# Layer-2 source expansion: division of PSUM evacuation between ScalarE and VectorE, its semaphores, and the operand of the group-end comparison

A Trainium2 kernel in raw Bass, reviewed for correctness before it was run.

## The reference

~~~python
import numpy as np
import jax
import jax.numpy as jnp
def _softmax(x, axis=-1):
    return jax.nn.softmax(x, axis=axis)
def _gelu(x):
    return jax.nn.gelu(x, approximate=True)
def _silu(x):
    return jax.nn.silu(x)
def _sigmoid(x):
    return jax.nn.sigmoid(x)
def _layernorm(x, axis=-1, eps=1e-05):
    m = jnp.mean(x, axis=axis, keepdims=True)
    v = jnp.var(x, axis=axis, keepdims=True)
    return (x - m) / jnp.sqrt(v + eps)
def _scatter_add(tgt, idx, src, axis=0):
    return tgt.at[idx].add(src)
def _segment_sum(src, seg, n):
    return jax.ops.segment_sum(src, seg, n)
kernel_name = 'mk_gnn_preln_d4_gnn_r8_81ebe8'
def setup_inputs(seed: int=0):
    np.random.seed(seed)
    _w = jnp.asarray
    def _rec_inputs():
        import jax
        import jax.numpy as jnp
        _gk = jax.random.key(seed)
        x = -0.000202 + 1 * jax.random.normal(jax.random.fold_in(_gk, 1), (12500, 64), jnp.float32)
        _s = jax.random.randint(jax.random.fold_in(_gk, 2), (100000,), 0, 12500, jnp.int32)
        _d = jax.random.randint(jax.random.fold_in(_gk, 3), (100000,), 0, 12500, jnp.int32)
        _loop = jnp.arange(12500, dtype=jnp.int32)
        src = jnp.concatenate([_s, _d, _loop])
        dst = jnp.concatenate([_d, _s, _loop])
        _o = jnp.argsort(dst, stable=True)
        src = src[_o]
        dst = dst[_o]
        edge_attr_64 = -5.16925e-05 + 1.00005 * jax.random.normal(jax.random.fold_in(_gk, 13), (212500, 64), jnp.float32)
        edge_weight = jax.random.uniform(jax.random.fold_in(_gk, 15), (212500,), jnp.float32, 0.0, 1)
        return (x, src, dst, edge_attr_64, edge_weight)
    x, src, dst, edge_attr_64, edge_weight = _rec_inputs()
    def _L0_gnn_setup():
        import jax, jax.numpy as jnp
        import numpy as np
        N = 12500
        E = 200000
        IN_F = 64
        OUT_F = 64
        BN_EPS = 1e-05
        def _t_o_inv_perm(n):
            idx = np.arange(n)
            p = idx * 4 % n + idx * 4 // n
            inv = np.empty(n, dtype=np.int64)
            inv[p] = idx
            return (p, inv)
        def make_hamilton(weight):
            r, i, j, k = jnp.split(weight, 4, axis=1)
            hamilton = jnp.concatenate([jnp.concatenate([r, -i, -j, -k], axis=1), jnp.concatenate([i, r, -k, j], axis=1), jnp.concatenate([j, k, r, -i], axis=1), jnp.concatenate([k, -j, i, r], axis=1)], axis=0)
            return hamilton
        key = jax.random.key(seed)
        ks = jax.random.split(key, 5)
        x = jax.random.normal(ks[0], (N, IN_F), dtype=jnp.float32)
        edge_row = jax.random.randint(ks[1], (E,), 0, N, dtype=jnp.int64)
        edge_col = jax.random.randint(ks[2], (E,), 0, N, dtype=jnp.int64)
        edge_val = jax.random.uniform(ks[3], (E,), dtype=jnp.float32)
        stdv = np.sqrt(6.0 / (IN_F // 4 + OUT_F))
        weight = jax.random.uniform(ks[4], (IN_F // 4, OUT_F), minval=-stdv, maxval=stdv, dtype=jnp.float32)
        gamma = jnp.ones((OUT_F,), dtype=jnp.float32)
        beta = jnp.zeros((OUT_F,), dtype=jnp.float32)
        return {'x': x, 'edge_row': edge_row, 'edge_col': edge_col, 'edge_val': edge_val, 'weight': weight, 'gamma': gamma, 'beta': beta}
    _L0_gnn_all = _L0_gnn_setup()
    _L0_gnn_in = {k: v for k, v in _L0_gnn_all.items() if k in ('weight', 'gamma', 'beta')}
    del _L0_gnn_all
    def _L1_gnn_setup():
        import jax, jax.numpy as jnp
        import numpy as np
        N_NODES = 12500
        N_EDGES = 156250
        D_IN = 64
        D_OUT = 64
        key = jax.random.key(seed)
        k1, k2, k3, k4 = jax.random.split(key, 4)
        features = jax.random.normal(k1, (N_NODES, D_IN), dtype=jnp.float32)
        limit = float(np.sqrt(6.0 / (D_IN + D_OUT)))
        weight = jax.random.uniform(k2, (D_IN, D_OUT), minval=-limit, maxval=limit, dtype=jnp.float32)
        bias = jnp.zeros((D_OUT,), dtype=jnp.float32)
        src = jax.random.randint(k3, (N_EDGES,), 0, N_NODES, dtype=jnp.int32)
        dst = jax.random.randint(k4, (N_EDGES,), 0, N_NODES, dtype=jnp.int32)
        return {'features': features, 'weight': weight, 'bias': bias, 'src': src, 'dst': dst, 'n_nodes': N_NODES}
    _L1_gnn_all = _L1_gnn_setup()
    _L1_gnn_in = {k: v for k, v in _L1_gnn_all.items() if k in ('weight', 'bias')}
    del _L1_gnn_all
    def _L2_gnn_setup():
        import jax, jax.numpy as jnp
        import numpy as np
        N_NODES = 12500
        N_EDGES = 200000
        D = 64
        key = jax.random.key(seed)
        ks = jax.random.split(key, 7)
        x = jax.random.normal(ks[0], (N_NODES, D), dtype=jnp.float32)
        edge_index = jax.random.randint(ks[1], (2, N_EDGES), 0, N_NODES, dtype=jnp.int64)
        edge_attr = jax.random.normal(ks[2], (N_EDGES, D), dtype=jnp.float32)
        s = 1.0 / np.sqrt(D)
        W1 = jax.random.normal(ks[3], (D, D), dtype=jnp.float32) * s
        b1 = jnp.zeros((D,), dtype=jnp.float32)
        W2 = jax.random.normal(ks[4], (D, D), dtype=jnp.float32) * s
        b2 = jnp.zeros((D,), dtype=jnp.float32)
        return {'x': x, 'edge_index': edge_index, 'edge_attr': edge_attr, 'W1': W1, 'b1': b1, 'W2': W2, 'b2': b2}
    _L2_gnn_all = _L2_gnn_setup()
    _L2_gnn_in = {k: v for k, v in _L2_gnn_all.items() if k in ('W1', 'b1', 'W2', 'b2')}
    del _L2_gnn_all
    def _L3_gnn_setup():
        import jax, jax.numpy as jnp
        import numpy as np
        EPS = 1e-05
        def _bn(h, g, b):
            m = h.mean(axis=0)
            v = ((h - m) ** 2).mean(axis=0)
            return (h - m) * jax.lax.rsqrt(v + EPS) * g + b
        key = jax.random.key(seed)
        ks = jax.random.split(key, 12)
        N, E, G = (6250, 100000, 16)
        Dn = De = Du = Dout = 64
        x = jax.random.normal(ks[0], (N, Dn), jnp.float32)
        edge_index = jax.random.randint(ks[1], (2, E), 0, N, jnp.int64)
        edge_attr = jax.random.normal(ks[2], (E, De), jnp.float32)
        u = jax.random.normal(ks[3], (G, Du), jnp.float32)
        batch = jnp.sort(jax.random.randint(ks[4], (N,), 0, G, jnp.int64))
        s = lambda k, i, o: jax.random.normal(k, (i, o), jnp.float32) * (1.0 / np.sqrt(i))
        return {'x': x, 'edge_index': edge_index, 'edge_attr': edge_attr, 'u': u, 'batch': batch, 'W1a': s(ks[5], Dn + De, Dout), 'g1a': jnp.ones((Dout,)), 'b1a': jnp.zeros((Dout,)), 'W1b': s(ks[6], Dout, Dout), 'g1b': jnp.ones((Dout,)), 'b1b': jnp.zeros((Dout,)), 'W2a': s(ks[7], Dn + Dout + Du, Dout), 'g2a': jnp.ones((Dout,)), 'b2a': jnp.zeros((Dout,)), 'W2b': s(ks[8], Dout, Dout), 'g2b': jnp.ones((Dout,)), 'b2b': jnp.zeros((Dout,))}
    _L3_gnn_all = _L3_gnn_setup()
    _L3_gnn_in = {k: v for k, v in _L3_gnn_all.items() if k in ('u', 'W1a', 'g1a', 'b1a', 'W1b', 'g1b', 'b1b', 'W2a', 'g2a', 'b2a', 'W2b', 'g2b', 'b2b')}
    del _L3_gnn_all
    return {'x': x, 'src': src, 'dst': dst, 'edge_attr_64': edge_attr_64, 'edge_weight': edge_weight, 'L0_gnn_weight': _L0_gnn_in['weight'], 'L0_gnn_gamma': _L0_gnn_in['gamma'], 'L0_gnn_beta': _L0_gnn_in['beta'], 'L1_gnn_weight': _L1_gnn_in['weight'], 'L1_gnn_bias': _L1_gnn_in['bias'], 'L2_gnn_W1': _L2_gnn_in['W1'], 'L2_gnn_b1': _L2_gnn_in['b1'], 'L2_gnn_W2': _L2_gnn_in['W2'], 'L2_gnn_b2': _L2_gnn_in['b2'], 'L3_gnn_u': _L3_gnn_in['u'], 'L3_gnn_W1a': _L3_gnn_in['W1a'], 'L3_gnn_g1a': _L3_gnn_in['g1a'], 'L3_gnn_b1a': _L3_gnn_in['b1a'], 'L3_gnn_W1b': _L3_gnn_in['W1b'], 'L3_gnn_g1b': _L3_gnn_in['g1b'], 'L3_gnn_b1b': _L3_gnn_in['b1b'], 'L3_gnn_W2a': _L3_gnn_in['W2a'], 'L3_gnn_g2a': _L3_gnn_in['g2a'], 'L3_gnn_b2a': _L3_gnn_in['b2a'], 'L3_gnn_W2b': _L3_gnn_in['W2b'], 'L3_gnn_g2b': _L3_gnn_in['g2b'], 'L3_gnn_b2b': _L3_gnn_in['b2b']}
def reference(x, src, dst, edge_attr_64, edge_weight, L0_gnn_weight, L0_gnn_gamma, L0_gnn_beta, L1_gnn_weight, L1_gnn_bias, L2_gnn_W1, L2_gnn_b1, L2_gnn_W2, L2_gnn_b2, L3_gnn_u, L3_gnn_W1a, L3_gnn_g1a, L3_gnn_b1a, L3_gnn_W1b, L3_gnn_g1b, L3_gnn_b1b, L3_gnn_W2a, L3_gnn_g2a, L3_gnn_b2a, L3_gnn_W2b, L3_gnn_g2b, L3_gnn_b2b):
    import jax
    import jax.numpy as jnp
    def _L0_gnn_ref(x, edge_row, edge_col, edge_val, weight, gamma, beta):
        import jax, jax.numpy as jnp
        import numpy as np
        N = 12500
        E = 200000
        IN_F = 64
        OUT_F = 64
        BN_EPS = 1e-05
        def _t_o_inv_perm(n):
            idx = np.arange(n)
            p = idx * 4 % n + idx * 4 // n
            inv = np.empty(n, dtype=np.int64)
            inv[p] = idx
            return (p, inv)
        def make_hamilton(weight):
            r, i, j, k = jnp.split(weight, 4, axis=1)
            hamilton = jnp.concatenate([jnp.concatenate([r, -i, -j, -k], axis=1), jnp.concatenate([i, r, -k, j], axis=1), jnp.concatenate([j, k, r, -i], axis=1), jnp.concatenate([k, -j, i, r], axis=1)], axis=0)
            return hamilton
        n_in = x.shape[1]
        n_out = weight.shape[1]
        hamilton = make_hamilton(weight)
        _, inv_in = _t_o_inv_perm(n_in)
        _, inv_out = _t_o_inv_perm(n_out)
        hamilton = hamilton[inv_in][:, inv_out]
        support = x @ hamilton
        msg = edge_val[:, None] * support[edge_col]
        out = jax.ops.segment_sum(msg, edge_row, num_segments=x.shape[0])
        mean = jnp.mean(out, axis=0)
        var = jnp.mean((out - mean) ** 2, axis=0)
        y = gamma * (out - mean) * jax.lax.rsqrt(var + BN_EPS) + beta
        return jnp.tanh(y)
    def _L1_gnn_ref(features, weight, bias, src, dst, n_nodes):
        import jax, jax.numpy as jnp
        import numpy as np
        N_NODES = 12500
        N_EDGES = 156250
        D_IN = 64
        D_OUT = 64
        ones_e = jnp.ones(src.shape[0], dtype=features.dtype)
        deg_out = jnp.maximum(jax.ops.segment_sum(ones_e, src, num_segments=n_nodes), 1.0)
        deg_in = jnp.maximum(jax.ops.segment_sum(ones_e, dst, num_segments=n_nodes), 1.0)
        h = features * (deg_out ** (-0.5))[:, None] @ weight
        rst = jax.ops.segment_sum(h[src], dst, num_segments=n_nodes)
        rst = rst * (deg_in ** (-0.5))[:, None] + bias
        return rst
    def _L2_gnn_ref(x, edge_index, edge_attr, W1, b1, W2, b2):
        import jax, jax.numpy as jnp
        import numpy as np
        N_NODES = 12500
        N_EDGES = 200000
        D = 64
        src = edge_index[0]
        dst = edge_index[1]
        msg = jax.nn.relu(x[src] + edge_attr)
        agg = jax.ops.segment_sum(msg, dst, num_segments=x.shape[0])
        h = x + agg
        h = jax.nn.relu(h @ W1 + b1)
        return h @ W2 + b2
    def _L3_gnn_ref(x, edge_index, edge_attr, u, batch, W1a, g1a, b1a, W1b, g1b, b1b, W2a, g2a, b2a, W2b, g2b, b2b):
        import jax, jax.numpy as jnp
        import numpy as np
        EPS = 1e-05
        def _bn(h, g, b):
            m = h.mean(axis=0)
            v = ((h - m) ** 2).mean(axis=0)
            return (h - m) * jax.lax.rsqrt(v + EPS) * g + b
        N = x.shape[0]
        row, col = (edge_index[0], edge_index[1])
        h = jnp.concatenate([x[col], edge_attr], axis=1)
        h = jax.nn.relu(_bn(h @ W1a, g1a, b1a))
        h = _bn(h @ W1b, g1b, b1b)
        seg = jax.ops.segment_sum(h, row, num_segments=N)
        cnt = jax.ops.segment_sum(jnp.ones((h.shape[0],), h.dtype), row, num_segments=N)
        agg = seg / jnp.maximum(cnt, 1.0)[:, None]
        h2 = jnp.concatenate([x, agg, u[batch]], axis=1)
        h2 = jax.nn.relu(_bn(h2 @ W2a, g2a, b2a))
        return _bn(h2 @ W2b, g2b, b2b)
    edge_index = jnp.stack([src, dst])
    batch0 = jnp.zeros((12500,), jnp.int32)
    h = jnp.maximum(_layernorm(x, axis=-1), 0.0)
    x = x + _L0_gnn_ref(h, src, dst, edge_weight, L0_gnn_weight, L0_gnn_gamma, L0_gnn_beta)
    h = jnp.maximum(_layernorm(x, axis=-1), 0.0)
    x = x + _L1_gnn_ref(h, L1_gnn_weight, L1_gnn_bias, src, dst, 12500)
    h = jnp.maximum(_layernorm(x, axis=-1), 0.0)
    x = x + _L2_gnn_ref(h, edge_index, edge_attr_64, L2_gnn_W1, L2_gnn_b1, L2_gnn_W2, L2_gnn_b2)
    h = jnp.maximum(_layernorm(x, axis=-1), 0.0)
    x = x + _L3_gnn_ref(h, edge_index, edge_attr_64, L3_gnn_u, batch0, L3_gnn_W1a, L3_gnn_g1a, L3_gnn_b1a, L3_gnn_W1b, L3_gnn_g1b, L3_gnn_b1b, L3_gnn_W2a, L3_gnn_g2a, L3_gnn_b2a, L3_gnn_W2b, L3_gnn_g2b, L3_gnn_b2b)
    return x
_drawn_inputs = setup_inputs
def setup_inputs(seed=0):
    import zlib
    import numpy as np
    out = dict(_drawn_inputs(seed))
    spreads = {'L0_gnn_gamma': (1.0, 0.6),
     'L0_gnn_beta': (0.0, 0.1),
     'L1_gnn_bias': (0.0, 0.1),
     'L2_gnn_b1': (0.0, 0.8),
     'L2_gnn_b2': (0.0, 0.718),
     'L3_gnn_g1a': (1.0, 0.6),
     'L3_gnn_b1a': (0.0, 0.8),
     'L3_gnn_g1b': (1.0, 0.6),
     'L3_gnn_b1b': (0.0, 0.8),
     'L3_gnn_g2a': (1.0, 0.6),
     'L3_gnn_b2a': (0.0, 0.8),
     'L3_gnn_g2b': (1.0, 0.6),
     'L3_gnn_b2b': (0.0, 0.753)}
    factors = {'L3_gnn_u': 8.0}
    for name, (base, spread) in spreads.items():
        noise = np.random.default_rng([zlib.crc32(name.encode()), seed]).standard_normal(out[name].shape)
        drawn = base * np.exp(spread * noise) if base else spread * noise
        out[name] = jnp.asarray(drawn.astype(out[name].dtype))
    for name, factor in factors.items():
        out[name] = (out[name] * factor).astype(out[name].dtype)
    return out
~~~

## The kernel before

This version passed the check below.

Parts that the change does not touch are left out, as marked.

~~~python
from contextlib import ExitStack
import concourse.bass as bass
from concourse import mybir
F32 = mybir.dt.float32
BF16 = mybir.dt.bfloat16
I32 = mybir.dt.int32
I16 = mybir.dt.int16
ALU = mybir.AluOpType
ACT = mybir.ActivationFunctionType
AX = mybir.AxisListType.X
ENG = mybir.EngineType
P = 128
N = 12500
E = 212500
D = 64
NB = -(-N // P)
NP = NB * P
LAST = N - (NB - 1) * P
NT = -(-E // P)
VALID = E - (NT - 1) * P
CH = 16
RING = 128
CHUNKS = RING // CH
UNIT = RING
TP = -(-NT // UNIT) * UNIT
ROUNDS = TP // UNIT
PAD = NP
LAG = 96
KS = TP + LAG
assert NT + NB - 1 <= KS
KC = -(-KS // P)
TS = 1760
GRAN = 4
assert TS * P >= E + (GRAN - 1) * NB + NB * (P - 1) and TS % 160 == 0
TRASH = TS * P
TSS = TS + -(-(TP * P - E) // P)
KT = -(-TS // P)
LEAST = -(-E // P)
GROUPS_D = 576
assert GROUPS_D * P * GRAN >= E + (GRAN - 1) * NB * NB + GRAN * NB * (P - 1)
TD = GROUPS_D * GRAN
TSX = -(-TS // P) * P
BLANK_ROW = TS * P
AIMED = 660
KD = -(-AIMED // P)
PARTS = 3 * D
# ... lines 47 to 50 left out
BODY_D = 24
BODIES_D = GROUPS_D // GRAN // BODY_D
GRAM_TILES = 12
TARGET_BANKS = 7
GRAM_TP = GROUPS_D // GRAN * GRAM_TILES
ROWS_N = GRAM_TP * P
assert ROWS_N >= E + (GRAN - 1) * NB + 2 * GRAN * P
ROWA = D + 1
BODY = 160
BODIES = TS // BODY
CB = 8
DEEP = 5
NOWHERE = NP - 1
LOW = 1e30
TAIL = 32
LOADS = 48
SLACK = 32
EARLY = SLACK - 4
PAIRS_EARLY = 56
BANK_COUNT = 8
BANK = 512
SPARE = NB + 2
BUCKETS = NB + 1
RW = D + 1
REC_LANE, REC_DST, REC_HID, REC_ATTR = RW, RW + 1, RW + 2, RW + 2 + D
REC = REC_ATTR + D
FIRST = RW + 2
SB = 16
Q = NB // 2
GP = 7
GROUPS = Q // GP
EPS = 1e-5
ACT_BUCKETS = 60
SHRUNK = 1 - 2.0 ** -17
BOTH = 2 * SPARE * RW
EXT = 3644
NODE = NB * RW
ARENA = 31104
SCRATCH = 4 * P + 2 * P + 2 * SPARE + 4 * SPARE
WEIGHTS = ("hamilton", "l1", "l2a", "l2b", "l3_h", "l3_b", "l3_x", "l3_agg", "l3_out")
VECTORS = ("gamma", "beta", "l2_b1", "l2_b2", "l3_u", "g2a", "b2a", "g2b", "b2b", "scale", "shift")
ROWS = ("l1_bias", "g1a", "b1a", "g1b", "b1b")
class Memory:
    pass
SERIAL = []
def new_semaphore(nc, name):
    SERIAL.append(name)
    return nc.alloc_semaphore(name=f"{name}_{len(SERIAL)}")
def sems(nc, *names):
    return {n: new_semaphore(nc, n) for n in names}
def ring(nc, name, n):
    return [new_semaphore(nc, f"{name}{i}_") for i in range(n)]
def node_rows(ap, lo, hi):
    return ap[lo * P:hi * P, :].rearrange("(b p) f -> p b f", p=P)
def allocate(nc, ctx):
    def sb(name, shape, dt=F32):
        return ctx.enter_context(nc.sbuf_tensor(name, shape, dt))
    def dram(name, shape, dt=F32):
        return nc.dram_tensor(name, shape, dt).ap()
# ... lines 110 to 247 left out
    m.banks = ctx.enter_context(nc.psum_tensor("banks", [P, 8 * 512], F32))
# ... lines 249 to 300 left out
def plan_edges(nc, m, a):
    with ExitStack() as ctx:
# ... lines 303 to 305 left out
        sb = lambda name, shape, dt=F32: ctx.enter_context(nc.sbuf_tensor(name, shape, dt))
# ... lines 307 to 542 left out
BANKS = ((0, 4), (4, GP))
# ... lines 544 to 672 left out
def ahead(k, n):
    return k + 1 + n
def group(nc, engine, plan, row, k, most):
    return run_values(nc, engine, plan[32 * row:32 * row + 1, bass.ds(k, 8)], most)
def scatter_by_source(nc, m, a):
    with ExitStack() as ctx:
# ... lines 679 to 692 left out
        QUAD = 4
# ... lines 694 to 737 left out
        def _(dve):
# ... lines 739 to 750 left out
            def beats(i, first, ranks):
# ... lines 752 to 764 left out
                def aim(c):
# ... lines 766 to 772 left out
                    v.tensor_scalar(tile, whole, 7, None, ALU.arith_shift_right).then_inc(s["moved"], 1)
                    dve.wait_ge(s["row"], i * quads + c * (CH // QUAD) + PAIRS_EARLY)
                    dve.wait_ge(s["moved"], turn + 3)
                    v.scalar_tensor_tensor(m.idx[:, to:to + CH], lane, float(TSS), tile, ALU.mult, ALU.add).then_inc(s["idx"], 1)
# ... lines 777 to 812 left out
        def _(pe):
# ... lines 814 to 830 left out
            def beats(i, first, with_pairs):
                blocks = {}
                for j in range(first, RING):
# ... lines 834 to 842 left out
                    if with_pairs and j % QUAD == 2:
                        n, c = j // QUAD, j // CH
                        if j < CH * c + QUAD:
                            pe.wait_ge(attr_in[c % 2], i * (8 * CHUNKS) + c // 2 * 16 + 16)
                        pe.wait_ge(s["row"], i * quads + n - 1 + PAIRS_EARLY)
                        for e in range(QUAD // 2):
                            pair = (QUAD // 2 * n + e) % (CH // 2)
# ... lines 850 to 861 left out
        def _(act):
            a_ = nc.scalar
            act.sem_inc(s["row"], PAIRS_EARLY)
            def compare(i, n):
                for e in range(QUAD):
                    t = i * RING + QUAD * n + e
                    a_.activation(m.below[:, (QUAD * n + e) % 8, 0:BUCKETS], m.base16[:, 0:BUCKETS], ACT.Sign,
                                  bias=m.pack[:, bass.ds(t, 1), 1], scale=-SHRUNK).then_inc(s["below"], 1)
            def quad(i, first=False, last=False):
                for n in range(quads):
                    j, q = QUAD * n, i * quads + n
# ... lines 873 to 888 left out
                    a_.activation(out[:, slot:slot + QUAD, REC_HID:REC_HID + D],
                                  m.psum[bank_of(n)][:, 0:QUAD * D].rearrange("p (s f) -> p s f", f=D), ACT.Copy).then_inc(s["row"], 1)
                    act.wait_ge(s["scaled"], q + 1)
                    a_.activation(z, m.zero[:, 0:1].to_broadcast([P, QUAD * D]), ACT.Copy).then_inc(s["cleared"], 1)
            for b in range(NB):
                if b % 8 == 0:
# ... lines 895 to 903 left out
        def _(pool):
            pool.wait_ge(s["filled"], 16 * NB)
            with pool.Fori(0, ROUNDS) as i:
                for j in range(RING):
# ... lines 908 to 911 left out
                    if j % QUAD == 0:
                        pool.wait_ge(s["row"], i * quads + j // QUAD + 1 + PAIRS_EARLY)
                        settle(pool)
                    nc.gpsimd.indirect_dma_start(m.sorted, bass.IndirectOffsetOnAxis(ap=m.idx[:, j % (4 * CH):j % (4 * CH) + 1], axis=0),
# ... lines 916 to 919 left out
def sum_by_source(nc, m, sums):
    with ExitStack() as ctx:
# ... lines 922 to 937 left out
        def _(sp):
            with sp.Fori(0, BODIES) as i:
                for c in range(chunks):
                    n = i * chunks + c
                    sp.wait_ge(s["summed"], n * SB + SB)
                    settle(sp)
                    sp.dma_start(rings[:, 0, tiles(c), :], records[:, bass.ds(n * SB, SB), 0:FIRST]).then_inc(rec_in[c % DEEP], 16)
# ... lines 945 to 949 left out
        def _(dve):
# ... lines 951 to 953 left out
            v.memset(m.dst_sorted[:, TS:TSX], float(NOWHERE))
            v.tensor_copy(m.numbers16[:, :, :], m.iota_row[:, :].unsqueeze(2).to_broadcast([P, P, CB])).then_inc(s["blank"], 1)
            v.sem_inc(s["rest"], 1)
            dve.wait_ge(s["blank"], 2)
            v.sem_inc(s["evacuated"], BANK_COUNT)
            with dve.Fori(0, BODIES) as i:
                for c in range(chunks):
                    n = i * chunks + c
                    dve.wait_ge(rec_in[c % DEEP], arrived(i, c))
                    dve.wait_ge(s["summed"], n * SB + SB)
                    lanes = m.lanes_sorted[:, bass.ds(n * SB, SB)]
                    v.tensor_copy(lanes.unsqueeze(2), rings[:, 0, tiles(c), REC_LANE:REC_LANE + 1]).then_inc(s["lanes"], 1)
# ... lines 966 to 976 left out
        def _(pe):
            pe.sem_inc(s["summed"], early)
            with pe.Fori(0, BODIES) as i:
                for c in range(chunks):
                    n = i * chunks + c
                    for half in range(SB // CB):
# ... lines 983 to 989 left out
                        for j in range(CB):
                            parts = upper[:, :, c % DEEP * SB + half * CB + j, 0:RW, 1]
                            to = m.banks[:, bass.ds(banks[j], width)].rearrange("p (n f) -> p n f", n=3)
                            nc.tensor.matmul(to, m.onehot16[:, c % DEEP, half, :, j], parts,
                                             start=False, stop=False, skip_group_check=True).then_inc(s["summed"], 1)
        @block.scalar
        def _(act):
            a = nc.scalar
            act.sem_inc(s["whole"], BANK_COUNT)
            for b in range(NB):
                if b % 8 == 0:
                    ends = bounded_values(nc, ENG.Activation, m.tiles_upto[0:1, b:min(b + 8, NB)], TS)
                act.wait_ge(s["summed"], ends[b % 8] + early)
                act.wait_ge(s["whole"], b + 1)
                settle(act)
                a.activation(m.part_sums[:, b % BANK_COUNT, :], m.banks[:, bank_of(b)], ACT.Copy).then_inc(s["copied"], 1)
                act.wait_ge(s["copied"], b + 1)
                a.activation(m.banks[:, bank_of(b)], m.zero[:, 0:1].to_broadcast([P, width]), ACT.Copy).then_inc(s["evacuated"], 1)
        @block.gpsimd
        def _(pool):
# ... lines 1010 to 1019 left out
def plan_targets(nc, m):
    with ExitStack() as ctx:
        s = sems(nc, "made", "turned", "numbers", "stored", "back", "clear", "known", "picked", "chosen")
        sb = lambda name, shape, dt=F32: ctx.enter_context(nc.sbuf_tensor(name, shape, dt))
# ... lines 1024 to 1146 left out
def split_parts(nc, m, with_lanes):
    with ExitStack() as ctx:
# ... lines 1149 to 1154 left out
        QUAD = BANK
# ... lines 1156 to 1167 left out
        def _(act):
            a = nc.scalar
            for n, rows in enumerate(halves):
                a.activation(part(0, rows), work[:, rows, :], ACT.Copy).then_inc(s["high"], 1)
            for n, rows in enumerate(halves):
                act.wait_ge(s["rest"], n + 1)
                a.activation(part(1, rows), rest[:, rows, :], ACT.Copy).then_inc(s["middle"], 1)
            if with_lanes:
                for n in range(0, TSX, QUAD):
                    act.wait_ge(s["lanes"], n // QUAD + 1)
                    size = min(QUAD, TSX - n)
                    a.activation(lane_rows[:, n:n + size], m.psum[n // QUAD][:, 0:size], ACT.Copy).then_inc(s["lanes_out"], 1)
        if with_lanes:
            @block.tensor
            def _(pe):
                for n in range(0, TSX, P):
                    done = nc.tensor.matmul(m.psum[n // QUAD][:, n % QUAD:n % QUAD + P], m.lanes_sorted[:, n:n + P], m.ident16[:, :],
                                            start=True, stop=True)
                    if (n + P) % QUAD == 0 or n + P == TSX:
                        done.then_inc(s["lanes"], 1)
            @block.sync
            def _(sp):
                sp.wait_ge(s["lanes_out"], -(-TSX // QUAD))
                sp.dma_start(m.lanes_dram.rearrange("(k t p) -> t k p", t=P, p=P), lane_rows.rearrange("t (k p) -> t k p", p=P)
                             ).then_inc(s["stored"], 16)
                sp.wait_ge(s["stored"], 16)
def expand_by_source(nc, m, layer):
    with ExitStack() as ctx:
        s = sems(nc, "blank", "turned", "expanded", "put_act", "put_dve", "dst", "summed", "added", "row", "reached", "found", "taken", "zeros")
        lanes_in = ring(nc, "lanes_in", 5)
        attr_in = ring(nc, "attr_in", 5)
        stored = ring(nc, "stored", 5)
        block = ctx.enter_context(nc.Block())
        chunks = BODY // SB
        assert chunks % 5 == 0 and chunks % 2 == 0
        records = m.sorted.rearrange("(p t) f -> p t f", p=P)
        to_dram = m.expanded2 if layer == 2 else m.expanded3
        quad = m.banks[:, :].rearrange("p (k c) -> p k c", c=BANK)
        out = m.row_out if layer == 2 else m.message
        out16 = m.row_out.rearrange("p c t f -> p (c t f)").bitcast(BF16).rearrange("p (c t f) -> p c t f", c=5, f=2 * ROW2)
        SET = 6
        FOUND = 2 * PARTS
        def sum_of(u, n):
            return quad[:, 2 * u:2 * u + 2, 0:2 * PARTS].rearrange("p k (t f) -> p k t f", f=PARTS)[:, :, :, n * D:(n + 1) * D]
        def rows_of(ring_, c, u):
            return ring_[:, c % 5, 4 * u:4 * u + 4, :].rearrange("p (k t) f -> p k t f", t=2)
        @block.sync
        def _(sp):
            def lanes(n, c):
                sp.dma_start(m.lane_rows[:, c % 5, :], m.lanes_dram[bass.ds(n * (SB * P), SB * P)].partition_broadcast(P)
                             ).then_inc(lanes_in[c % 5], 16)
            def attr(n, c):
                sp.dma_start(m.attr_rows[:, c % 5, :, :], records[:, bass.ds(n * SB, SB), REC_ATTR:REC]).then_inc(attr_in[c % 5], 16)
            def store(n, c):
                if layer == 2:
                    sp.wait_ge(s["put_act"], n * 2 + 2 + 2)
                    sp.wait_ge(s["put_dve"], n * 2 + 2 + 2)
                    sp.wait_ge(s["dst"], n + 1)
                else:
                    sp.wait_ge(s["row"], n * 4 + 4)
                settle(sp)
                sp.dma_start(to_dram[bass.ds(n * (SB * P), SB * P), :].rearrange("(t p) f -> p t f", p=P), out[:, c % 5, :, :]
                             ).then_inc(stored[c % 5], 16)
            def step(n, c, more):
                if more:
                    sp.wait_ge(s["turned"], n + 1)
                    settle(sp)
                    lanes(n + 5, c)
                if more == "all":
                    if layer == 3:
                        sp.wait_ge(s["added"], n * 4 + 4 + 4)
                        settle(sp)
                        attr(n + 5, c)
                store(n, c)
            sp.dma_start(to_dram[BLANK_ROW:BLANK_ROW + GRAN, :], m.zero[0:GRAN, 0:ROW2 if layer == 2 else ROW3]).then_inc(s["zeros"], 16)
            for c in range(5):
                lanes(c, c)
                if layer == 3:
                    attr(c, c)
            with sp.Fori(0, BODIES - 1) as i:
                for c in range(chunks):
                    step(i * chunks + c, c, "all")
            for c in range(chunks):
                step((BODIES - 1) * chunks + c, c, "all" if c < chunks - 5 else "lanes" if c == chunks - 5 else "")
            for c in range(5):
                sp.wait_ge(stored[c], 16 * (TS // SB // 5))
            sp.wait_ge(s["zeros"], 16)
        @block.vector
        def _(dve):
            v = nc.vector
            if layer == 2:
                v.memset(out16[:, :, :, PARTS:PARTS + 2].rearrange("p c t f -> p (c t) f"), 1.0).then_inc(s["blank"], 1)
                v.memset(out16[:, :, :, PARTS + 4:2 * ROW2].rearrange("p c t f -> p (c t) f"), 0.0).then_inc(s["blank"], 1)
                dve.wait_ge(s["blank"], 2)
            v.sem_inc(s["expanded"], 2 * 4)
            v.sem_inc(s["put_dve"], 2)
            v.sem_inc(s["taken"], 2)
            v.sem_inc(s["added"], 4)
            def turn(i, c):
                n = i * chunks + c
                dve.wait_ge(lanes_in[c % 5], i * (chunks // 5 * 16) + c // 5 * 16 + 16)
                dve.wait_ge(s["expanded"], n * 4 + 4)
                v.tensor_scalar(m.turned16[:, c % 2, :], m.lane_rows[:, c % 5, :], m.lane_no[:, :], None, ALU.is_equal
                                ).then_inc(s["turned"], 1)
            def reach(i, c):
                n = i * chunks + c
                dve.wait_ge(s["expanded"], n * 4 + 4)
                for e in range(SET):
                    v.tensor_scalar(m.reached[0:BUCKETS, c % 2, e, :], m.iota_row[0:BUCKETS, :], m.group_ends[0:BUCKETS, bass.ds(n * SET + e, 1)],
                                    None, ALU.is_ge).then_inc(s["reached"], 1)
            def take(i, c, u):
                n = i * chunks + c
                v.tensor_reduce(m.found[:, bass.ds(n * SET + u // 2 * (SET // 2), SET // 2)],
                                quad[:, 2 * u + 1, FOUND:FOUND + 3 * (SET // 2)].rearrange("p (e n) -> p e n", n=3), AX, ALU.add
                                ).then_inc(s["taken"], 1)
            def put(i, c, u):
                n = i * chunks + c
                dve.wait_ge(s["expanded"], n * 4 + u + 1 + 2 * 4)
                to = rows_of(out16, c, u)[:, :, :, 0:PARTS]
                v.tensor_copy(to, quad[:, 2 * u:2 * u + 2, 0:2 * PARTS].rearrange("p k (t f) -> p k t f", f=PARTS)).then_inc(s["put_dve"], 1)
                take(i, c, u)
            def add(i, c, u):
                n = i * chunks + c
                k = n * 4 + u
                dve.wait_ge(s["expanded"], k + 1 + 2 * 4)
                if u == 0:
                    dve.wait_ge(attr_in[c % 5], i * (chunks // 5 * 16) + c // 5 * 16 + 16)
                to, attr = rows_of(out, c, u), rows_of(m.attr_rows, c, u)
                v.tensor_tensor(to, sum_of(u, 0), attr, ALU.add).then_inc(s["summed"], 1)
                dve.wait_ge(s["summed"], 2 * k + 1)
                v.tensor_tensor(to, to, sum_of(u, 1), ALU.add).then_inc(s["summed"], 1)
                dve.wait_ge(s["summed"], 2 * k + 2)
                v.tensor_tensor(to, to, sum_of(u, 2), ALU.add).then_inc(s["added"], 1)
            def body(i, first):
                for c in range(chunks):
                    if first and c == 0:
                        turn(i, c)
                    turn(i, c + 1)
                    if layer == 2:
                        reach(i, c)
                    if not first or c >= 5:
                        dve.wait_ge(stored[c % 5], i * (chunks // 5 * 16) + c // 5 * 16)
                    for u in range(4):
                        if layer == 3:
                            add(i, c, u)
                        elif u % 2:
                            put(i, c, u)
            body(0, True)
            with dve.Fori(1, BODIES) as i:
                body(i, False)
            if layer == 2:
                dve.wait_ge(s["taken"], TS // SB * 2 + 2)
                dve.wait_ge(s["found"], 1)
                v.scalar_tensor_tensor(m.found, m.granule_no, float(GRAN), m.found, ALU.mult, ALU.add).then_inc(s["found"], 1)
                dve.wait_ge(s["found"], 2)
                v.tensor_scalar(m.granule, m.found, float(BLANK_ROW), None, ALU.min)
        @block.tensor
        def _(pe):
            parts = m.parts.rearrange("p b f -> p (b f)")
            with pe.Fori(0, BODIES) as i:
                for c in range(chunks):
                    n = i * chunks + c
                    pe.wait_ge(s["turned"], n + 1)
                    for u in range(4):
                        k = n * 4 + u
                        if u % 2 == 0:
                            numbers = run_values(nc, ENG.PE, m.sorted_block[:, bass.ds(n * SB + 4 * u, 8)], NB)
                        if layer == 3:
                            pe.wait_ge(s["added"], k + 1)
                        elif u % 2:
                            pe.wait_ge(s["put_dve"], n * 2 + u // 2 + 1)
                            pe.wait_ge(s["taken"], n * 2 + u // 2 + 1)
                        else:
                            pe.wait_ge(s["put_act"], n * 2 + u // 2 + 1)
                        settle(pe)
                        for j in range(4):
                            done = nc.tensor.matmul(quad[:, 2 * u + j // 2, j % 2 * PARTS:(j % 2 + 1) * PARTS],
                                                    m.turned16[:, c % 2, (4 * u + j) * P:(4 * u + j + 1) * P],
                                                    parts[:, bass.ds(numbers[4 * (u % 2) + j] * PARTS, PARTS)], start=True, stop=True)
                        if layer == 2 and u % 2:
                            for e in range(SET // 2):
                                g = u // 2 * (SET // 2) + e
                                if e == 0:
                                    pe.wait_ge(s["reached"], n * SET + g + SET // 2)
                                done = nc.tensor.matmul(quad[:, 2 * u + 1, FOUND + 3 * e:FOUND + 3 * e + 3],
                                                        m.reached[0:BUCKETS, c % 2, g, :],
                                                        m.group_steps[0:BUCKETS, bass.ds(n * SET + g, 1), :].rearrange("p e n -> p (e n)"),
                                                        start=True, stop=True)
                        done.then_inc(s["expanded"], 1)
        @block.scalar
        def _(act):
            a = nc.scalar
            def body(i, first):
                for c in range(chunks):
                    n = i * chunks + c
                    if layer == 2 and (not first or c >= 5):
                        act.wait_ge(stored[c % 5], i * (chunks // 5 * 16) + c // 5 * 16)
                    for u in range(4):
                        if layer == 3:
                            act.wait_ge(s["added"], n * 4 + u + 1 + 4)
                            rows = out[:, c % 5, 4 * u:4 * u + 4, :]
                            a.activation(rows, rows, ACT.Relu).then_inc(s["row"], 1)
                        elif u % 2 == 0:
                            act.wait_ge(s["expanded"], n * 4 + u + 1 + 2 * 4)
                            a.activation(rows_of(out16, c, u)[:, :, :, 0:PARTS],
                                         quad[:, 2 * u:2 * u + 2, 0:2 * PARTS].rearrange("p k (t f) -> p k t f", f=PARTS),
                                         ACT.Copy).then_inc(s["put_act"], 1)
            act.sem_inc(s["put_act"], 2)
            body(0, True)
            with act.Fori(1, BODIES) as i:
                body(i, False)
        if layer == 2:
            @block.gpsimd
            def _(pool):
                def body(i, first):
                    for c in range(chunks):
                        if not first or c >= 5:
                            pool.wait_ge(stored[c % 5], i * (chunks // 5 * 16) + c // 5 * 16)
                        settle(pool)
                        nc.gpsimd.tensor_copy(m.row_out[:, c % 5, :, DST2:DST2 + 1],
                                              m.dst_sorted[:, bass.ds((i * chunks + c) * SB, SB)].unsqueeze(2)).then_inc(s["dst"], 1)
                body(0, True)
                with pool.Fori(1, BODIES) as i:
                    body(i, False)
                pool.wait_ge(s["reached"], TS // SB * SET)
                nc.gpsimd.iota(m.granule_no, pattern=[[P, AIMED]], base=0, channel_multiplier=1,
                               allow_small_or_imprecise_dtypes=True).then_inc(s["found"], 1)
def sum_by_target(nc, m, a, layer):
    with ExitStack() as ctx:
        s = sems(nc, "blank", "known", "lanes", "rest", "lo", "onehot", "aimed", "room", "summed", "copied", "evacuated",
                 "grammed", "halfway", "whole", "kept", "attr_lanes", "attr_rest", "attr_lo", "attr_onehot", "attr_copied")
        deep = 3
# ... lines 1400 to 1411 left out
        FIRST_ATTR = 200
# ... lines 1413 to 1424 left out
        AIM = 4
# ... lines 1426 to 1428 left out
        SHARE = NB // (BODIES_D + 1)
# ... lines 1430 to 1462 left out
        def _(dve):
# ... lines 1464 to 1497 left out
            with dve.Fori(0, BODIES_D) as i:
                if layer == 2:
                    add_bias(i * SHARE)
                for c in range(BODY_D):
# ... lines 1502 to 1504 left out
                    aim(n + AIM, c + AIM)
                    dve.wait_ge(s["summed"], n * SB + SB + early - 2 * SB)
                    lanes = m.lanes_target[:, bass.ds(n * SB, SB)]
                    if layer == 2:
# ... lines 1509 to 1524 left out
            dve.wait_ge(s["evacuated"], TARGET_BANKS + NB)
            dve.wait_ge(s["summed"], early + TD)
            dve.wait_ge(s["grammed"], 3 + 2 * BODIES_D * BODY_D if layer == 2 else 2 + BODIES_D * BODY_D)
            v.tensor_tensor(total[:, :, 0:D], sums[:, :, 0:D], sums[:, :, D:2 * D], ALU.add).then_inc(s["halfway"], 1)
            if layer == 2:
                v.tensor_copy(total[:, :, D:RW], sums[:, :, PARTS:PARTS + 1])
            dve.wait_ge(s["halfway"], 1)
            v.tensor_tensor(total[:, :, 0:D], total[:, :, 0:D], sums[:, :, 2 * D:PARTS], ALU.add).then_inc(s["whole"], 1)
            if layer == 3:
                v.tensor_copy(m.gram[:, 0:D], gram)
        @block.tensor
        def _(pe):
            pe.sem_inc(s["grammed"], 3 if layer == 2 else 2)
            pe.sem_inc(s["summed"], early)
            with pe.Fori(0, BODIES_D) as i:
                for c in range(BODY_D):
# ... lines 1541 to 1547 left out
                    for j in range(SB):
# ... lines 1549 to 1553 left out
                        nc.tensor.matmul(to, onehot[:, c % 2, j // CB, :, j % CB], values,
                                         start=False, stop=False, skip_group_check=True).then_inc(s["summed"], 1)
                    if layer == 3:
                        pe.wait_ge(attr_in[c % 2], i * (BODY_D // 2 * 16) + c // 2 * 16 + 16)
# ... lines 1558 to 1572 left out
        def _(act):
            a_ = nc.scalar
            for b in range(NB):
                if b % 8 == 0:
                    ends = bounded_values(nc, ENG.Activation, m.target_upto[0:1, b:min(b + 8, NB)], TD)
                    if layer == 2:
                        attr_ends = bounded_values(nc, ENG.Activation, m.attr_upto[0:1, b:min(b + 8, NB)], TD // CB)
                act.wait_ge(s["summed"], ends[b % 8] + early)
                if layer == 2:
                    act.wait_ge(s["grammed"], attr_ends[b % 8] + 3)
                settle(act)
                bank = b % TARGET_BANKS * BANK
                a_.activation(sums[:, b, :], m.banks[:, bank:bank + width], ACT.Copy).then_inc(s["copied"], 1)
                if layer == 2:
                    if b >= 2:
                        act.wait_ge(attr_out[b % 2], b // 2 * 16)
                    a_.activation(m.attr_parts[b % 2], m.banks[:, bank + FIRST_ATTR:bank + used], ACT.Copy).then_inc(s["attr_copied"], 1)
                    act.wait_ge(s["attr_copied"], b + 1)
                    act.dma_start(m.attr_sums[:, b * PARTS:(b + 1) * PARTS], m.attr_parts[b % 2]).then_inc(attr_out[b % 2], 16)
                act.wait_ge(s["copied"], b + 1)
                a_.activation(m.banks[:, bank:bank + used], m.zero[:, 0:1].to_broadcast([P, used]), ACT.Copy).then_inc(s["evacuated"], 1)
            if layer == 2:
                for done in attr_out:
                    act.wait_ge(done, NB // 2 * 16)
        @block.gpsimd
        def _(pool):
            with pool.Fori(0, BODIES_D) as i:
                for c in range(BODY_D):
                    n = i * BODY_D + c
                    pool.wait_ge(s["aimed"], n + 1)
                    for g in range(groups):
                        pool.wait_ge(s["summed"], n * SB + g * GRAN + GRAN)
                        settle(pool)
                        at = (c % deep * SB + g * GRAN) * row
# ... lines 1607 to 1610 left out
def gather_by_source(nc, m):
    with ExitStack() as ctx:
# ... lines 1613 to 1615 left out
        GRAM = 4
        lanes, scale = m.psum[7][:, 0:P], m.psum[7][:, P:P + D]
        hid_of = lambda n: m.psum[5 + n % 2][:, :].rearrange("p (s f) -> p s f", f=D)
        SLOTS = 5 * CB
# ... lines 1620 to 1635 left out
        def _(dve):
# ... lines 1637 to 1640 left out
            v.memset(slots[:, :, D:RW], 1.0).then_inc(s["blank"], 1)
            v.tensor_copy(lanes, m.iota_row[:, :]).then_inc(s["copied"], 1)
            v.tensor_copy(scale, m.scale_row[:, 0:D]).then_inc(s["copied"], 1)
            dve.wait_ge(s["copied"], 2)
            def aim(n, c):
                v.tensor_copy(m.idx[:, tiles(c)], m.dst_sorted[:, bass.ds(n * CB, CB)]).then_inc(s["aimed"], 1)
            def prepare(i, c):
# ... lines 1648 to 1650 left out
                v.tensor_tensor(hid_of(c), rec[:, tiles(c), REC_HID:REC_HID + D], scale.unsqueeze(1).to_broadcast([P, CB, D]),
                                ALU.mult).then_inc(s["taken"], 1)
                dve.wait_ge(s["summed"], n * CB + (SLOTS - 3 * CB))
                v.tensor_tensor(m.onehot8[:, c % 4, :, :], lanes.unsqueeze(1).to_broadcast([P, CB, P]),
                                rec[:, tiles(c), REC_LANE:REC_LANE + 1].to_broadcast([P, CB, P]),
                                ALU.is_equal).then_inc(s["onehot"], 1)
                dve.wait_ge(s["taken"], n + 1)
            def add_hid(i, j):
                dve.wait_ge(gathered[j % SLOTS], landed(i, j))
                to = slots[:, j % SLOTS, 0:D]
                v.tensor_tensor(to, to, hid_of(j // CB)[:, j % CB, :], ALU.add).then_inc(s["sum"], 1)
            def add_block(i, j, blocks):
                k = i * BODY + j
                dve.wait_ge(s["summed"], ahead(k, SLOTS))
                dve.wait_ge(s["added"], k + SLOTS)
                rows = m.both[:, bass.ds(blocks[j] * RW, RW)]
                v.tensor_tensor(rows[:, 0:D], rows[:, 0:D], m.psum[j % 4][:, 0:D], ALU.add).then_inc(s["added"], 1)
            for c in range(4):
                aim(c, c)
# ... lines 1670 to 1680 left out
        def _(pe):
# ... lines 1682 to 1684 left out
            with pe.Fori(0, BODIES) as i:
                for j in range(BODY):
# ... lines 1687 to 1690 left out
                    if j % CB == 0:
                        pe.wait_ge(s["onehot"], i * chunks + c + 1)
                    pe.wait_ge(s["added"], ahead(k - 4, SLOTS))
                    nc.tensor.matmul(m.psum[j % 4][:, 0:D], m.onehot8[:, c % 4, j % CB, :], row[:, 0:D],
                                     start=True, stop=True).then_inc(s["summed"], 1)
            nc.tensor.matmul(m.psum[GRAM][0:D, 0:RW], m.zero[:, 0:D], m.zero[:, 0:RW], start=False, stop=True,
                             skip_group_check=True).then_inc(s["gram_done"], 1)
        @block.scalar
        def _(act):
            with act.Fori(0, BODIES) as i:
                for j in range(BODY):
                    act.wait_ge(s["sum"], ahead(i * BODY + j, SLOTS))
                    row = slots[:, j % SLOTS, 0:D]
                    nc.scalar.activation(row, row, ACT.Relu).then_inc(s["message"], 1)
            act.wait_ge(s["gram_done"], 1)
            nc.scalar.activation(m.gram[:, 0:RW], m.psum[GRAM][0:D, 0:RW], ACT.Copy)
        @block.gpsimd
        def _(pool):
            with pool.Fori(0, BODIES) as i:
                for j in range(BODY):
                    if j % CB == 0:
                        pool.wait_ge(s["aimed"], i * chunks + j // CB + 1)
                    pool.wait_ge(s["summed"], i * BODY + j + 1)
                    settle(pool)
                    nc.gpsimd.indirect_dma_start(slots[:, j % SLOTS, 0:D], None, m.table,
# ... lines 1716 to 1756 left out
def columns_of(nc, m, terms, to, func=ACT.Copy, bias=None, stats=False):
    T = len(terms)
    assert T <= 2
    units = GROUPS * T
    with ExitStack() as ctx:
# ... lines 1762 to 1776 left out
        def _(pe):
# ... lines 1778 to 1786 left out
            def multiply(i, n):
# ... lines 1788 to 1790 left out
                if t == 0:
                    pe.wait_ge(s["put"], two_before(g) if T == 1 else after(g))
                for b, (lo, hi) in enumerate(BANKS):
                    pe.wait_ge(s["columns"], after(u, b + 1))
# ... lines 1795 to 1800 left out
        def _(act):
# ... lines 1802 to 1804 left out
            def copy(i, n):
# ... lines 1806 to 1808 left out
                for b, (lo, hi) in enumerate(BANKS):
# ... lines 1810 to 1812 left out
                    a.activation(part(g, lo, hi) if terms[t][1] is None else m.turned[n % 2][:, lo * P:hi * P],
                                 m.psum[n % 2 * 2 + b][:, 0:(hi - lo) * P], ACT.Copy).then_inc(s["columns"], 1)
            def finish(i, n):
                u, g, t = place(i, n)
                if terms[t][1] is None or t < T - 1:
                    return
                for b, (lo, hi) in enumerate(BANKS):
                    act.wait_ge(s["product"], after(u, b + 1))
                    settle(act)
                    a.activation(part(g, lo, hi), m.psum[out_bank(n) + b][:, 0:(hi - lo) * P], func, **kw).then_inc(s["put"], 1)
            act.sem_inc(s["product"], 4)
            in_pairs(act, units, finish, lead=copy)
# ... lines 1825 to 1830 left out
def product_of_columns(nc, m, frm, weight, to, bias=None, norm=None, stats=False):
    with ExitStack() as ctx:
# ... lines 1833 to 1835 left out
        def _(pe):
            def body(i, n):
                g = 2 * i + n
                pe.wait_ge(s["put"], two_before(g))
                if norm is not None:
                    pe.wait_ge(s["normed"], g + 1)
# ... lines 1842 to 1849 left out
        def _(act):
            kw = {} if bias is None else {"bias": bias[:, :]}
            def body(i, n):
                g = 2 * i + n
                for b, (lo, hi) in enumerate(BANKS):
                    act.wait_ge(s["product"], after(g, b + 1))
                    settle(act)
                    nc.scalar.activation(to[:, bass.ds(g * (GP * P) + lo * P, (hi - lo) * P)],
                                         m.psum[n * 2 + b][:, 0:(hi - lo) * P],
                                         ACT.Copy if bias is None else ACT.Identity, **kw).then_inc(s["put"], 1)
            def normalize(i, n):
                g = 2 * i + n
# ... lines 1862 to 1872 left out
def add_columns(nc, m, frm, norm=None, out=None):
    with ExitStack() as ctx:
# ... lines 1875 to 1897 left out
        if out is not None:
            @block.sync
            def _(sp):
                for g in range(GROUPS):
                    lo, hi = 2 * GP * g, min(2 * GP * (g + 1), NB - 1)
                    sp.wait_ge(s["put"], after(g, 2))
                    sp.dma_start(node_rows(out, lo, hi), m.x[:, lo:hi, :]).then_inc(s["stored"], 16)
                sp.dma_start(out[(NB - 1) * P:N, :], m.x[0:LAST, NB - 1, :]).then_inc(s["stored"], 16)
                sp.wait_ge(s["stored"], 16 * (GROUPS + 1))
        @block.tensor
        def _(pe):
            def body(i, n):
                g = 2 * i + n
                pe.wait_ge(s["put"], two_before(g))
                pe.wait_ge(s["brought"], g + 1)
                for b, (lo, hi) in enumerate(BANKS):
# ... lines 1914 to 2196 left out
_SHAPE = (N, D)
def kernel(**inputs):
# ... lines 2199 to 2204 left out
    def give(name, array):
        array = np.ascontiguousarray(array)
        arrays[f"in_{name}"] = array
        given[name] = nc.dram_tensor(f"in_{name}", array.shape, mybir.dt.from_np(array.dtype), kind="ExternalInput").ap()
# ... lines 2209 to 2238 left out
    out = nc.dram_tensor("out_0", _SHAPE, F32, kind="ExternalOutput").ap()
# ... lines 2240 to 2243 left out
~~~

## The change

In `expand_by_source` for layer 2, ScalarE now evacuates all four PSUM pairs of a chunk, where ScalarE and VectorE used to take alternate pairs. VectorE keeps the lane comparison, the `reach` comparison and the small `take` reduction. One semaphore, `put`, replaces `put_act` and `put_dve`, and ScalarE waits for `taken` before it reads a bank that VectorE also reads. The `reach` comparison reads the 16-bit iota row so that VectorE can use a faster mode.

~~~diff
--- before.py
+++ after.py
@@ -1192,9 +1192,9 @@
                              ).then_inc(s["stored"], 16)
                 sp.wait_ge(s["stored"], 16)
 def expand_by_source(nc, m, layer):
     with ExitStack() as ctx:
-        s = sems(nc, "blank", "turned", "expanded", "put_act", "put_dve", "dst", "summed", "added", "row", "reached", "found", "taken", "zeros")
+        s = sems(nc, "blank", "turned", "expanded", "put", "dst", "summed", "added", "row", "reached", "found", "taken", "zeros")
         lanes_in = ring(nc, "lanes_in", 5)
         attr_in = ring(nc, "attr_in", 5)
         stored = ring(nc, "stored", 5)
         block = ctx.enter_context(nc.Block())
@@ -1219,10 +1219,9 @@
             def attr(n, c):
                 sp.dma_start(m.attr_rows[:, c % 5, :, :], records[:, bass.ds(n * SB, SB), REC_ATTR:REC]).then_inc(attr_in[c % 5], 16)
             def store(n, c):
                 if layer == 2:
-                    sp.wait_ge(s["put_act"], n * 2 + 2 + 2)
-                    sp.wait_ge(s["put_dve"], n * 2 + 2 + 2)
+                    sp.wait_ge(s["put"], n * 4 + 4 + 4)
                     sp.wait_ge(s["dst"], n + 1)
                 else:
                     sp.wait_ge(s["row"], n * 4 + 4)
                 settle(sp)
@@ -1257,11 +1256,9 @@
             v = nc.vector
             if layer == 2:
                 v.memset(out16[:, :, :, PARTS:PARTS + 2].rearrange("p c t f -> p (c t) f"), 1.0).then_inc(s["blank"], 1)
                 v.memset(out16[:, :, :, PARTS + 4:2 * ROW2].rearrange("p c t f -> p (c t) f"), 0.0).then_inc(s["blank"], 1)
-                dve.wait_ge(s["blank"], 2)
             v.sem_inc(s["expanded"], 2 * 4)
-            v.sem_inc(s["put_dve"], 2)
             v.sem_inc(s["taken"], 2)
             v.sem_inc(s["added"], 4)
             def turn(i, c):
                 n = i * chunks + c
@@ -1272,21 +1269,16 @@
             def reach(i, c):
                 n = i * chunks + c
                 dve.wait_ge(s["expanded"], n * 4 + 4)
                 for e in range(SET):
-                    v.tensor_scalar(m.reached[0:BUCKETS, c % 2, e, :], m.iota_row[0:BUCKETS, :], m.group_ends[0:BUCKETS, bass.ds(n * SET + e, 1)],
+                    v.tensor_scalar(m.reached[0:BUCKETS, c % 2, e, :], m.iota16[0:BUCKETS, :], m.group_ends[0:BUCKETS, bass.ds(n * SET + e, 1)],
                                     None, ALU.is_ge).then_inc(s["reached"], 1)
             def take(i, c, u):
                 n = i * chunks + c
+                dve.wait_ge(s["expanded"], n * 4 + u + 1 + 2 * 4)
                 v.tensor_reduce(m.found[:, bass.ds(n * SET + u // 2 * (SET // 2), SET // 2)],
                                 quad[:, 2 * u + 1, FOUND:FOUND + 3 * (SET // 2)].rearrange("p (e n) -> p e n", n=3), AX, ALU.add
                                 ).then_inc(s["taken"], 1)
-            def put(i, c, u):
-                n = i * chunks + c
-                dve.wait_ge(s["expanded"], n * 4 + u + 1 + 2 * 4)
-                to = rows_of(out16, c, u)[:, :, :, 0:PARTS]
-                v.tensor_copy(to, quad[:, 2 * u:2 * u + 2, 0:2 * PARTS].rearrange("p k (t f) -> p k t f", f=PARTS)).then_inc(s["put_dve"], 1)
-                take(i, c, u)
             def add(i, c, u):
                 n = i * chunks + c
                 k = n * 4 + u
                 dve.wait_ge(s["expanded"], k + 1 + 2 * 4)
@@ -1304,15 +1296,15 @@
                         turn(i, c)
                     turn(i, c + 1)
                     if layer == 2:
                         reach(i, c)
-                    if not first or c >= 5:
+                    if layer == 3 and (not first or c >= 5):
                         dve.wait_ge(stored[c % 5], i * (chunks // 5 * 16) + c // 5 * 16)
                     for u in range(4):
                         if layer == 3:
                             add(i, c, u)
                         elif u % 2:
-                            put(i, c, u)
+                            take(i, c, u)
             body(0, True)
             with dve.Fori(1, BODIES) as i:
                 body(i, False)
             if layer == 2:
@@ -1333,13 +1325,12 @@
                         if u % 2 == 0:
                             numbers = run_values(nc, ENG.PE, m.sorted_block[:, bass.ds(n * SB + 4 * u, 8)], NB)
                         if layer == 3:
                             pe.wait_ge(s["added"], k + 1)
-                        elif u % 2:
-                            pe.wait_ge(s["put_dve"], n * 2 + u // 2 + 1)
-                            pe.wait_ge(s["taken"], n * 2 + u // 2 + 1)
                         else:
-                            pe.wait_ge(s["put_act"], n * 2 + u // 2 + 1)
+                            pe.wait_ge(s["put"], k + 1)
+                            if u % 2:
+                                pe.wait_ge(s["taken"], n * 2 + u // 2 + 1)
                         settle(pe)
                         for j in range(4):
                             done = nc.tensor.matmul(quad[:, 2 * u + j // 2, j % 2 * PARTS:(j % 2 + 1) * PARTS],
                                                     m.turned16[:, c % 2, (4 * u + j) * P:(4 * u + j + 1) * P],
@@ -1366,14 +1357,18 @@
                         if layer == 3:
                             act.wait_ge(s["added"], n * 4 + u + 1 + 4)
                             rows = out[:, c % 5, 4 * u:4 * u + 4, :]
                             a.activation(rows, rows, ACT.Relu).then_inc(s["row"], 1)
-                        elif u % 2 == 0:
+                        else:
                             act.wait_ge(s["expanded"], n * 4 + u + 1 + 2 * 4)
+                            if u % 2:
+                                act.wait_ge(s["taken"], n * 2 + u // 2 + 1 + 2)
                             a.activation(rows_of(out16, c, u)[:, :, :, 0:PARTS],
                                          quad[:, 2 * u:2 * u + 2, 0:2 * PARTS].rearrange("p k (t f) -> p k t f", f=PARTS),
-                                         ACT.Copy).then_inc(s["put_act"], 1)
-            act.sem_inc(s["put_act"], 2)
+                                         ACT.Copy).then_inc(s["put"], 1)
+            if layer == 2:
+                act.wait_ge(s["blank"], 2)
+                act.sem_inc(s["put"], 4)
             body(0, True)
             with act.Fori(1, BODIES) as i:
                 body(i, False)
         if layer == 2:
~~~

## The check

The check is the build for the chip, then a run in the instruction-level simulator with its race detector on. The run must end, and the outputs must be finite and agree with the reference within bounds. The ways it can end:

A. it passes
B. a data race: two accesses to the same memory (SBUF, PSUM or DRAM) that nothing orders, a PSUM bank conflict among them
C. a semaphore race: a wait that different increments can meet, or an increment or clear that is not ordered with a wait and can change what the wait sees
D. deadlock or hang: instructions wait on each other for ever, whether the build finds the cycle, the simulator stops, or the run times out
E. NaN or inf turns up in an output or on the way
F. wrong values: finite, but they differ from the reference by more than the check allows
G. a read of memory that was never written or still holds another tile's data, or an access out of bounds
H. the build refuses the kernel: no space, an operand or instruction that the hardware rules do not allow, or a check of the builder such as low-precision accumulation
I. the chip stops the program with an error

## The review, before the run

Let k = 4n + u, with 110 chunks (1760 / 16) in 11 bodies of ten. PSUM pair u is banks 2u and 2u+1.

**PSUM, PE against ScalarE.** PE waits `pe.wait_ge(s["put"], k + 1)`. The seed is 4, so this means k−3 real puts, the last of which is put k−4, the previous use of this pair. ScalarE waits `expanded` for k+1+8. The seed is 8, so this means k+1 real groups, exactly the one it reads. Both counts hold on every trip because, after the seeds, `put` comes from ScalarE alone and `expanded` from PE alone, each in order.

**PSUM, VectorE against ScalarE.** `take` reads columns 384 to 392 of bank 2u+1 for odd u, and ScalarE now reads the same bank. The PSUM page of the Trainium skill counts two engines reading one bank and quadrant at once as a collision, so these reads need an order. `act.wait_ge(s["taken"], n * 2 + u // 2 + 1 + 2)` gives it: take (n, u) is number 2n + u//2 + 1 after a seed of 2. For even u, VectorE reads nothing in the pair. While ScalarE reads banks 2 and 3, VectorE can at most be in bank 7.

**PE against `take`.** The wait `n * 2 + u // 2 + 1` means 2n + u//2 − 1 real takes, which is the take of (n−1, u). `take` lost the wait it inherited from `put` and gained its own `expanded` wait with the same threshold.

**Output ring `row_out`.** ScalarE writes columns 0 to PARTS after waiting `stored[c % 5]` for `i*32 + c//5*16`, the number of earlier stores of that slot times 16. Pool keeps the same wait for the destination column. VectorE no longer writes this ring in layer 2 after its memsets, so dropping its `stored` wait is right. Layer 3 keeps that wait for `add`.

**Store.** SP waits `put` at 4n+8, which is 4n+4 real puts, so all of chunk n, and `dst` at n+1. Each slot has only one store in flight.

**Blank columns.** VectorE's own `blank` wait is gone. ScalarE now waits `blank` ≥ 2 before seeding `put` and before any put. SP reaches the memsets through `put`, so the order is transitive. The memset columns, the parts and the destination word are disjoint.

**Deadlock.** VectorE runs `turn(n+1)`, `reach(n)`, then the takes of n. `turn(n+1)` needs 4n real groups, which is chunk n−1 finished. PE on chunk n needs `turned` n+1, which was issued one step earlier. An odd put needs its take, and the take needs only PE's group. PE needs only puts and takes of the previous chunk. No cycle appears. The extra `turn(110)` still has its `lanes` load.

**Ends.** `taken` finishes at 222, which equals `TS // SB * 2 + 2`. `reached` finishes at 660. Before VectorE writes `granule`, its last `take` has waited for PE's last group, as before. In layer 3 `put` is neither seeded nor waited on.

**Numerics.** ScalarE's Copy from fp32 PSUM to bf16 carries values selected by a one-hot from bf16 parts, so the conversion is exact on either engine. A bf16 iota of 0 to 127 is exact, and the group end stays a per-partition scalar; the VectorE page of the Trainium skill says such an operand is converted on load.

**Least trusted: `m.iota16[0:BUCKETS, :]`.** Its allocation, width, dtype and first write are in omitted lines. It must be 128 columns wide to match `m.reached[0:BUCKETS, c % 2, e, :]`, hold 0 to 127, and not share memory with anything rewritten before or during this phase. A stale row would corrupt `found`, and from it the rows gathered later. A missing one would stop the build.

Chances: A 81%, B 4%, C 1%, D 2%, E 1%, F 5%, G 3%, H 3%, I 0%.

Forecast: A.

## The result

The version passed the check. It also gave the right result on a Trainium2 chip.

## An earlier try

An earlier version of this change failed with a data race:

~~~text
PsumBankConflict: PSUM bank conflict (core 0): Activation READ(banks) and the earlier DVE READ(banks) both use PSUM bank 3, partitions 0-31, and nothing orders them: the earlier instruction is DVE instruction #8132 and engine Activation is only synchronized with DVE instructions through #8128. Two engines may not access one 2048-byte PSUM bank within the same 32-partition quadrant at the same time, reads included and whether or not their bytes overlap (here partitions 0-127 on DVE and 0-127 on Activation): the bank is one single-ported RAM per partition and the hardware does not arbitrate. On trn2 the NEFF runs to completion and NRT reports TRAINIUM_NC_ERROR_TYPE_PSUM_COLLISION (NRT_EXEC_COMPLETED_WITH_ERR, code 1004), a colliding read can return corrupted data and a colliding Activation or DVE write is mostly dropped; measured for every pairing of a PE write, an Activation read or write and a DVE read or write in one block, clean across quadrants and across banks. Order the two with a semaphore wait, or put them on different banks. (neuron-cc's scheduler fences such pairs, in a pass concourse does not run; Tile serializes the accesses to each PSUM bank.)
[cut]
~~~

From that version to this one:

~~~diff
--- before.py
+++ after.py
@@ -1354,18 +1354,20 @@
                     if layer == 2 and (not first or c >= 5):
                         act.wait_ge(stored[c % 5], i * (chunks // 5 * 16) + c // 5 * 16)
                     for u in range(4):
                         if layer == 3:
                             act.wait_ge(s["added"], n * 4 + u + 1 + 4)
                             rows = out[:, c % 5, 4 * u:4 * u + 4, :]
                             a.activation(rows, rows, ACT.Relu).then_inc(s["row"], 1)
                         else:
                             act.wait_ge(s["expanded"], n * 4 + u + 1 + 2 * 4)
+                            if u % 2:
+                                act.wait_ge(s["taken"], n * 2 + u // 2 + 1 + 2)
                             a.activation(rows_of(out16, c, u)[:, :, :, 0:PARTS],
                                          quad[:, 2 * u:2 * u + 2, 0:2 * PARTS].rearrange("p k (t f) -> p k t f", f=PARTS),
                                          ACT.Copy).then_inc(s["put"], 1)
             if layer == 2:
                 act.wait_ge(s["blank"], 2)
                 act.sem_inc(s["put"], 4)
             body(0, True)
             with act.Fori(1, BODIES) as i:
                 body(i, False)
~~~

## Why

The riskiest place is PSUM bank 2u+1 for odd u. Before the change, VectorE both copied the odd pairs and ran `take` on them, so its own order sufficed. After it, ScalarE copies columns 0 to 383 of those banks, while VectorE reads columns 384 to 392 of the same bank through `quad[:, 2 * u + 1, FOUND:FOUND + 3 * (SET // 2)]`. The bytes are disjoint, but two engines may not access one bank and quadrant at the same time, reads included and whether or not their bytes overlap, as the message of the earlier try says.

What orders the two is `act.wait_ge(s["taken"], n * 2 + u // 2 + 1 + 2)`. The seed of `taken` is 2, and take (n, u) for odd u is number 2n + u//2 + 1 after it, so ScalarE starts only when that very take has completed.

The earlier try decides this point. Its only difference was that the `taken` wait was missing, and the race detector reported `Activation READ(banks) and the earlier DVE READ(banks) both use PSUM bank 3`. Bank 3 is 2u+1 for u = 1. Both readers waited for the same `expanded` group, and nothing stood between them.

A threshold one lower would have met only the previous take and left the same gap (not run).

The opposite direction is closed through PE. The take of chunk n+1 waits for `expanded` of its own group. PE writes that group only after `pe.wait_ge(s["put"], k + 1)`, which with the seed of 4 means the put four groups earlier, the last read of that pair. Had the seed stayed 2, PE would have waited for put k−2 in place of put k−4: at k = 0 it would pass, and at k = 2 it would need put 0 done, an unneeded tightening. The last store would then hang, since at n = 109 it asks `put` for 444 and only 442 would arrive (not run).

`take` once stood inside `put`, behind its `expanded` wait. The change gives it `dve.wait_ge(s["expanded"], n * 4 + u + 1 + 2 * 4)`, the same threshold. Without that line VectorE could read the bank while PE writes it (not run).

The output ring keeps one waiter per writer. ScalarE and Pool wait on `stored[c % 5]`. VectorE writes layer 2's ring only in the memsets, so its wait can go there, while `if layer == 3 and (not first or c >= 5)` keeps it for `add`.

The store needs 4n + 8 of `put`, which is 4n + 4 real puts, all of chunk n. The memsets reach the store through ScalarE's `act.wait_ge(s["blank"], 2)`, which precedes its seed and every put. That wait is guarded by `layer == 2`. Unguarded, it would hang layer 3, where nothing increments `blank` (not run).

No cycle arises. An odd put needs its take, the take needs PE's group, and PE's group needs puts and takes of the chunk before, `turned` n+1, and `reached` for its `FOUND` products. `reach(n)` follows `turn(n + 1)`, which needs chunk n−1 finished and its lane load, which SP issues before its loop or in the step of chunk n−4.

For numerics, ScalarE's Copy replaces VectorE's copy on the odd pairs, from the same source to the same bf16 rows.

The allocation and filling of `m.iota16` are in lines left out. The pass shows that its use here builds, is not reported as racing and leads to right outputs; it does not show which line orders its write. Nothing shown settles whether the new split is faster.

## On a chip

The version also gave the right result on a Trainium2 chip, as the result states; that speaks for that run. By the PSUM page of the Trainium skill a bank collision near the edge of the overlap window can return wrong data without an error, so one clean chip run would prove less than the ordering wait does. No time was shown.

## The review in hindsight

The forecast was right, and the deciding step was the paragraph headed "PSUM, VectorE against ScalarE". It saw that ScalarE "now reads the same bank" as `take`, that two engines reading one bank and quadrant at once collide, and it counted the threshold `n * 2 + u // 2 + 1 + 2` against the seed of 2. The earlier try failed exactly where that wait was absent.

There is one real gap. The deadlock paragraph says "PE needs only puts and takes of the previous chunk", but the odd groups also run `pe.wait_ge(s["reached"], n * SET + g + SET // 2)`. That wait closes easily: for u = 1 it asks 6n + 3 and for u = 3 it asks 6n + 6, both supplied by `reach(n)`, whose own wait is for chunk n−2 and which stands behind `turn(n + 1)`, whose waits are for chunk n−1 and a lane load. The conclusion stands, but the step was not written down.

Naming `m.iota16` as the place of least trust was reasonable, since its definition is left out and could not be closed by a line of code.

## What to carry to other kernels

When work moves from one engine to another, list what else the old engine still reads or writes in the same PSUM bank: running on one engine kept the two accesses from colliding before, and afterwards something that orders them, such as a semaphore wait, or a different bank or quadrant must. Judge this by bank and quadrant, with reads against reads included; the failed try here was two reads of disjoint columns of one bank. Count the new wait against the seed so that it names the access of the same trip, and check that a small operation taken out of a larger helper still has the wait it used to inherit.
